# A change to a kernel

A Trainium2 kernel in raw Bass. Each change is traced through the code before it is run; then its result is given, and at the end why.

## The inputs

The reference program's inputs, by name, type and shape:

~~~text
x: float32 [3327, 256]
adj: float32 [3327, 3327]
L0_gnn_W: float32 [256, 256]
L0_gnn_We: float32 [8, 1]
L0_gnn_be: float32 [8]
L0_gnn_a_src: float32 [8, 32]
L0_gnn_a_dst: float32 [8, 32]
L0_gnn_Wr: float32 [256, 256]
L0_gnn_br: float32 [256]
L0_ffn_ln1_w: float32 [256]
L0_ffn_ln2_w: float32 [256]
L0_ffn_wq: float32 [256, 256]
L0_ffn_wk: float32 [128, 256]
L0_ffn_wv: float32 [128, 256]
L0_ffn_wo: float32 [256, 256]
L0_ffn_router_w: float32 [8, 256]
L0_ffn_w1: float32 [8, 682, 256]
L0_ffn_w2: float32 [8, 256, 682]
L0_ffn_w3: float32 [8, 682, 256]
~~~

## The kernel

This version passes the check below. Parts that the changes do not touch are left out, as marked.

~~~python
from contextlib import ExitStack
import numpy as np
import concourse.bass as bass
from concourse import mybir
F32 = mybir.dt.float32
F32R = mybir.dt.float32r
U32 = mybir.dt.uint32
I32 = mybir.dt.int32
ALU = mybir.AluOpType
ACT = mybir.ActivationFunctionType
AX_X = mybir.AxisListType.X
P = 128
N = 3327
NT = -(-N // P)
NP = NT * P
C = 256
KC = C // P
GH, GD = 8, 32
ROW = C + GH
Q4 = 4
QW = NP // Q4
SLOTS = 16
CAND = Q4 * 8
EPS = 1e-5
ROUNDS = NP // 8
FAR = float(2 ** 20)
LOW = -1e30
HD = 64
NQK = 6
QKV = (NQK + 2) * HD
SCALE = HD ** -0.5
EPS_RMS = 1e-6
NE = 8
HID = 682
HH = HID // 2
KH = -(-HID // P)
LIST = (2 * NP + NE * (P - 1)) // P + (2 * NP + NE * (P - 1)) // P % 2
ZW = LIST * C // 16
def zero(v):
    return isinstance(v, int) and v == 0
def tiles(eng, body):
    for b in range(2):
        body(0, b)
    with eng.Fori(1, NT // 2) as i:
        for b in range(2):
            body(i, b)
def fours(eng, body):
    for b in range(4):
        body(0, b)
    with eng.Fori(1, NT // 4) as i:
        for b in range(4):
            body(i, b)
    for b in range(NT % 4):
        body(NT // 4, b)
def rounds(eng, body, last=NT // 2):
    body(1)
    with eng.Fori(2, last) as i:
        body(i)
def spread(nc, link, stats, mean, diff, raw, var, done):
    m0, v0, m1, v1 = (stats[:, :, k] for k in (1, 2, 4, 5))
    link(nc.vector.tensor_tensor(mean, m0, m1, ALU.add))
    link(nc.vector.tensor_scalar(mean, mean, 0.5, None, ALU.mult))
    link(nc.vector.tensor_tensor(diff, m0, m1, ALU.subtract))
    link(nc.vector.scalar_tensor_tensor(diff, diff, 0.25, diff, ALU.mult, ALU.mult))
    link(nc.vector.tensor_tensor(raw, v0, v1, ALU.add))
    link(nc.vector.scalar_tensor_tensor(raw, raw, 1.0 / C, diff, ALU.mult, ALU.add))
    nc.vector.tensor_scalar(var, raw, EPS, None, ALU.add).then_inc(done, 1)
def table(nc, d, s):
    with ExitStack() as ctx:
        sb = lambda name, shape, dt=F32: ctx.enter_context(nc.sbuf_tensor(name, shape, dt))
        pb = lambda name: ctx.enter_context(nc.psum_tensor(name, [P, 512], F32))
        sem = lambda name: ctx.enter_context(nc.semaphore(name))
        wcat = sb("wcat", [P, KC, C + 2 * GH])
        wnat = sb("wnat", [P, KC, C])
        ablk = sb("ablk", [P, KC, 2 * GH])
        wrT = sb("wrT", [P, KC, C])
        br = sb("br", [P, C])
        be = sb("be", [P, GH])
        xn = [sb(f"xn{b}", [P, C]) for b in range(2)]
        xnT = [sb(f"xnT{b}", [P, KC, P]) for b in range(2)]
        hs = [sb(f"hs{b}", [P, ROW + GH]) for b in range(2)]
        stats = sb("stats", [P, NT, 6])
        mean, diff, var, rstd = (sb(n, [P, NT]) for n in ("mean", "diff", "var", "rstd"))
        psT = pb("psT")
        psH, psR = ([pb(f"ps{n}{b}") for b in range(2)] for n in "HR")
        psW = pb("psW")[:, 0:KC * 2 * GH].rearrange("p (k n) -> p k n", k=KC)
# ... lines 87 to 92 stand in the diff
        varred = sem("varred")
        rooted = sem("rooted")
        xn_ready = sem("xn_ready")
        xnT_ps = sem("xnT_ps")
        xnT_ready = sem("xnT_ready")
        proj = sem("proj")
        hs_ready = sem("hs_ready")
        based = sem("based")
        step = sem("step")
# ... lines 102 to 109 stand in the diff
            def store(i, b):
                sp.wait_ge(hs_ready, 2 * i + b + 1)
                sp.dma_start(d.table[bass.ds(i * (2 * P) + b * P, P), :], hs[b][:, 0:ROW]).then_inc(table_out[b], 16)
            tiles(sp, store)
            sp.wait_ge(based, NT)
            sp.dma_start(d.base[:, :].rearrange("(t p) c -> p t c", p=P), s.x1[:, :, :]).then_inc(s.base_out, 16)
            for b in range(2):
                sp.wait_ge(table_out[b], 16 * (NT // 2))
        @block.gpsimd
        def _(pool):
            for b in range(3):
                nc.gpsimd.memset(s.rows[b][:, :, :], 0.0)
        @block.scalar
        def _(act):
            for dst, src in ((wnat, d.w), (wcat[:, :, 0:C], d.wT), (wrT, d.wrT)):
                act.dma_start(dst[:, :, :], src[:, :].rearrange("(k p) n -> p k n", p=P)).then_inc(weights_in, 16)
            act.dma_start(ablk[:, :, :], d.ablk[:, :].rearrange("(k p) n -> p k n", p=P)).then_inc(weights_in, 16)
            act.dma_start(s.ident[:, :], d.ident[:, :]).then_inc(weights_in, 16)
            act.dma_start(be[:, :], d.be[:, :]).then_inc(small_in, 16)
            act.dma_start(br[:, :], d.br[:, :]).then_inc(small_in, 16)
            act.wait_ge(fold_ps, 1)
            act.wait_ge(weights_in, 80)
            nc.scalar.activation(wcat[:, :, C:C + 2 * GH], psW[:, :, :], ACT.Copy).then_inc(fold_sb, 1)
            act.wait_ge(varred, 1)
            nc.scalar.activation(var[:, :], var[:, :], ACT.Sqrt).then_inc(rooted, 1)
            def copy_x(t, b):
                act.wait_ge(xnT_ps, t + 1)
                if not zero(t) and not (b == 1 and isinstance(t, int)):
                    act.wait_ge(proj, t - 1)
                nc.scalar.activation(xnT[b][:, :, :].rearrange("p k n -> p (k n)"), psT[:, 0:C], ACT.Copy).then_inc(xnT_ready, 1)
            def copy_h(i, b):
                act.wait_ge(proj, 2 * i + b + 1)
                if not zero(i):
                    act.wait_ge(table_out[b], 16 * i)
                    act.wait_ge(based, 2 * i + b - 1)
                nc.scalar.activation(hs[b][:, :], psH[b][:, 0:ROW + GH], ACT.Copy).then_inc(hs_ready, 1)
            copy_x(0, 0)
            copy_x(1, 1)
            copy_h(0, 0)
            def both(i):
                copy_x(2 * i, 0)
                copy_h(i - 1, 1)
                copy_x(2 * i + 1, 1)
                copy_h(i, 0)
            rounds(act, both)
            copy_h(NT // 2 - 1, 1)
        @block.tensor
        def _(pe):
            pe.wait_ge(weights_in, 80)
            for k in range(KC):
                for o in range(KC):
                    last = nc.tensor.matmul(psW[:, k, :], wnat[:, o, k * P:(k + 1) * P], ablk[:, o, :],
                                            start=(o == 0), stop=(o == KC - 1), skip_group_check=True)
            last.then_inc(fold_ps, 1)
            pe.wait_ge(fold_sb, 1)
            def turn(t, b):
                pe.wait_ge(xn_ready, t + 1)
                if not zero(t):
                    pe.wait_ge(xnT_ready, t)
                for k in range(KC):
                    last = nc.tensor.transpose(psT[:, k * P:(k + 1) * P], xn[b][:, k * P:(k + 1) * P], s.ident[:, :])
                last.then_inc(xnT_ps, 1)
            def project(i, b):
                t = 2 * i + b
                pe.wait_ge(xnT_ready, t + 1)
                if not zero(i):
                    pe.wait_ge(hs_ready, t - 1)
                    pe.wait_ge(based, t - 1)
                for ps, w in ((psH[b], wcat), (psR[b], wrT)):
                    n = w.shape[2]
                    for k in range(KC):
                        last = nc.tensor.matmul(ps[:, 0:n], xnT[b][:, k, :], w[:, k, :], start=(k == 0), stop=(k == KC - 1))
                last.then_inc(proj, 1)
            turn(0, 0)
            turn(1, 1)
            project(0, 0)
            def both(i):
                turn(2 * i, 0)
                project(i - 1, 1)
                turn(2 * i + 1, 1)
                project(i, 0)
            rounds(pe, both)
            project(NT // 2 - 1, 1)
        @block.vector
        def _(dve):
            at = [0]
            def link(ins):
# ... lines 197 to 206 stand in the diff
            dve.wait_ge(rooted, 1)
            link(nc.vector.reciprocal(rstd[:, :], var[:, :]))
            dve.wait_ge(small_in, 32)
            def norm(t, b):
                if not (isinstance(t, int) and t < 2):
                    dve.wait_ge(xnT_ps, t - 1)
                nc.vector.tensor_scalar(xn[b][:, :], s.x1[:, t, :], mean[:, bass.ds(t, 1)], rstd[:, bass.ds(t, 1)],
                                        ALU.subtract, ALU.mult).then_inc(xn_ready, 1)
            def base(t, b):
                dve.wait_ge(xn_ready, t + 1)
                nc.vector.tensor_tensor(s.x1[:, t, :], s.x1[:, t, :], br[:, :], ALU.add).then_inc(step, 1)
                dve.wait_ge(step, at[0] + t + 1)
                dve.wait_ge(hs_ready, t + 1)
                nc.vector.tensor_tensor(s.x1[:, t, :], s.x1[:, t, :], psR[b][:, 0:C], ALU.add)
                nc.vector.tensor_tensor(s.ssrc[:, t, :], hs[b][:, ROW:ROW + GH], be[:, :], ALU.add).then_inc(based, 1)
            norm(0, 0)
            norm(1, 1)
            with dve.Fori(0, NT // 2 - 1) as i:
                for b in range(2):
                    norm(2 * i + b + 2, b)
                    base(2 * i + b, b)
            for b in range(2):
                base(NT - 2 + b, b)
def build_crowded(s):
    def crowded(eng):
        return eng.value_load(s.crowded[0:1, 0:1], min_val=0, max_val=1)
    return crowded
def entries(nc, d, s):
    with ExitStack() as ctx:
        sb = lambda name, shape, dt=F32: ctx.enter_context(nc.sbuf_tensor(name, shape, dt))
        sem = lambda name: ctx.enter_context(nc.semaphore(name))
        iota = sb("iota", [P, CAND])
        qoff = sb("qoff", [P, CAND])
        cval = sb("cval", [P, CAND])
        cval2 = sb("cval2", [P, CAND])
        cidx = sb("cidx", [P, CAND], U32)
        cidf = sb("cidf", [P, CAND])
        pos = sb("pos", [P, SLOTS], U32)
        posf = sb("posf", [P, SLOTS])
        pick = sb("pick", [P, SLOTS, CAND])
        idf = sb("idf", [P, SLOTS])
        gone = sb("gone", [P, SLOTS])
        over = sb("over", [P, NT, Q4 + 1])
        overm = sb("overm", [P, 1])
        overall = sb("overall", [P, 1])
        best = [sb(f"best{b}", [P, SLOTS]) for b in range(3)]
        cols = [sb(f"cols{b}", [P, SLOTS], U32) for b in range(3)]
        z = [sb(f"z{b}", [P, SLOTS, GH]) for b in range(3)]
        vw = sb("vw", [P, SLOTS, GH])
        low = sb("low", [P, SLOTS])
        top = sb("top", [P, GH])
        total = sb("total", [P, GH])
        psA = ctx.enter_context(nc.psum_tensor("psA", [P, 512], F32))
        consts_in = sem("econsts_in")
        searched = sem("searched")
        named = sem("named")
        turn = sem("turn")
        gathered = [sem(f"gathered{b}") for b in range(3)]
        scored = sem("scored")
        raised = sem("raised")
        weighted = sem("weighted")
        summed = sem("summed")
        added = sem("added1")
        search_step = sem("search_step")
        weigh_step = sem("weigh_step")
        tick = sem("search_tick")
        over_one = sem("over_one")
        over_all = sem("over_all")
        block = ctx.enter_context(nc.Block())
        def threes(eng, body):
            for b in range(3):
                body(0, b)
            with eng.Fori(1, NT // 3) as i:
                for b in range(3):
                    body(i, b)
            for b in range(NT % 3):
                body(NT // 3, b)
        @block.sync
        def _(sp):
            for dst, src in ((s.we, d.we), (iota, d.iota), (qoff, d.qoff)):
# ... lines 287 to 290 left out
            with sp.Fori(1, NT // 3) as i:
# ... lines 292 to 296 left out
        def _(pool):
            def gather(i, b):
                t = 3 * i + b
                if not zero(i):
                    pool.wait_ge(summed, t - 2)
                    pool.sem_inc(turn, 1)
                pool.wait_ge(named, t + 1)
                pool.sem_inc(turn, 1)
                for k in range(SLOTS):
                    pool.indirect_dma_start(s.rows[b][:, k, :], None, d.table[:, :],
                                            bass.IndirectOffsetOnAxis(cols[b][:, k:k + 1], 0),
                                            bounds_check=NP - 1, oob_is_err=False).then_inc(gathered[b], 16)
# ... lines 309 to 327 left out
        def _(dve):
# ... lines 329 to 331 left out
            def step(i, b, search=True, weigh=True):
# ... lines 333 to 339 left out
                if search:
# ... lines 341 to 346 left out
                    dve.sem_inc(tick, 1)
# ... lines 348 to 350 left out
                    nc.vector.tensor_copy(over[:, t, 0:Q4], cval[:, :].rearrange("p (q e) -> p q e", e=8)[:, :, 7])
                    for q in range(Q4):
                        ins = nc.vector.max_index(cidx[:, 8 * q:8 * q + 8], cval[:, 8 * q:8 * q + 8], s.adj[b][:, q * QW:(q + 1) * QW])
                    ins.then_inc(searched, 1)
                    nc.vector.max(values[:, 0:8], cval[:, :]).then_inc(search_step, 1)
                if weigh:
                    zb = z[ob][:, :, :]
                    zh = zb.rearrange("p s h -> p h s")
                    each = lambda a: a.unsqueeze(1).to_broadcast([P, SLOTS, GH])
                    slot = lambda a: a.unsqueeze(2).to_broadcast([P, SLOTS, GH])
                    if not zero(o):
                        dve.wait_ge(weighted, o)
                    nc.vector.tensor_scalar(low[:, :], older[:, :], 0.0, LOW, ALU.is_le, ALU.mult)
                    nc.vector.tensor_tensor(vw[:, :, :], slot(older[:, :]), each(s.we[:, :]), ALU.mult).then_inc(weigh_step, 1)
                if search:
                    found(5)
                    nc.vector.tensor_scalar(gone[:, 0:8], values[:, 0:8], 0.0, FAR, ALU.is_le, ALU.mult)
                    nc.vector.match_replace(cval2[:, :], values[:, 0:8], cval[:, :], -3e38).then_inc(search_step, 1)
                    nc.vector.max_index(pos[:, 0:8], values[:, 0:8], cval[:, :]).then_inc(search_step, 1)
                if weigh:
                    dve.wait_ge(gathered[ob], 16 * SLOTS * (oi + 1))
                    nc.vector.tensor_tensor(zb, s.rows[ob][:, :, C:ROW], each(s.ssrc[:, bass.ds(o, 1), :].rearrange("p a h -> p (a h)")), ALU.add).then_inc(weigh_step, 1)
                if search:
                    found(7)
                    nc.vector.tensor_copy(posf[:, 0:8], pos[:, 0:8]).then_inc(search_step, 1)
                    nc.vector.max(values[:, 8:16], cval2[:, :]).then_inc(search_step, 1)
                if weigh:
                    weighed(2)
                    nc.vector.tensor_tensor(zb, zb, vw[:, :, :], ALU.add).then_inc(weigh_step, 1)
                if search:
                    found(9)
                    nc.vector.tensor_scalar(gone[:, 8:16], values[:, 8:16], 0.0, FAR, ALU.is_le, ALU.mult)
                    nc.vector.max_index(pos[:, 8:16], values[:, 8:16], cval2[:, :]).then_inc(search_step, 1)
                if weigh:
                    weighed(3)
                    nc.vector.scalar_tensor_tensor(zb, zb, 0.2, zb, ALU.mult, ALU.max).then_inc(weigh_step, 1)
                if search:
                    if zero(t):
                        dve.wait_ge(consts_in, 48)
                    found(10)
                    nc.vector.tensor_copy(posf[:, 8:16], pos[:, 8:16]).then_inc(search_step, 1)
                    nc.vector.tensor_tensor(cidf[:, :], cidx[:, :], qoff[:, :], ALU.add).then_inc(search_step, 1)
                if weigh:
                    weighed(4)
                    nc.vector.tensor_tensor(zb, zb, slot(low[:, :]), ALU.add).then_inc(weigh_step, 1)
                if search:
                    wide = [P, SLOTS, CAND]
                    found(12)
                    nc.vector.tensor_tensor(pick[:, :, :], iota[:, :].unsqueeze(1).to_broadcast(wide),
                                            posf[:, :].unsqueeze(2).to_broadcast(wide), ALU.is_equal).then_inc(search_step, 1)
                if weigh:
                    weighed(5)
                    nc.vector.tensor_reduce(top[:, :], zh, AX_X, ALU.max).then_inc(weigh_step, 1)
                if search:
                    found(13)
                    nc.vector.tensor_tensor(pick[:, :, :], pick[:, :, :], cidf[:, :].unsqueeze(1).to_broadcast(wide), ALU.mult).then_inc(search_step, 1)
                if weigh:
                    weighed(6)
                    nc.vector.tensor_tensor(zb, zb, each(top[:, :]), ALU.subtract).then_inc(scored, 1)
                if search:
                    found(14)
                    nc.vector.tensor_reduce(idf[:, :], pick[:, :, :], AX_X, ALU.add).then_inc(search_step, 1)
                if weigh:
                    dve.wait_ge(raised, o + 1)
                    nc.vector.tensor_reduce(total[:, :], zh, AX_X, ALU.add).then_inc(weigh_step, 1)
                if search:
                    found(15)
                    nc.vector.tensor_tensor(cols[b][:, :], idf[:, :], gone[:, :], ALU.add).then_inc(named, 1)
                    nc.vector.tensor_copy(over[:, t, Q4:Q4 + 1], values[:, SLOTS - 1:SLOTS])
                if weigh:
                    weighed(7)
                    nc.vector.reciprocal(total[:, :], total[:, :]).then_inc(weigh_step, 1)
                    weighed(8)
                    nc.vector.tensor_tensor(zb, zb, each(total[:, :]), ALU.mult).then_inc(weigh_step, 1)
                    h = s.rows[ob][:, :, 0:C].rearrange("p s (h d) -> p s h d", d=GD)
                    weighed(9)
                    nc.vector.tensor_tensor(h, h, zb.unsqueeze(3).to_broadcast([P, SLOTS, GH, GD]), ALU.mult).then_inc(weighted, 1)
            def add(t):
                dve.wait_ge(summed, t + 1)
                nc.vector.tensor_tensor(s.x1[:, t, :], s.x1[:, t, :], psA[:, 0:C], ALU.add).then_inc(added, 1)
# ... lines 431 to 441 stand in the diff
            step(1, 2)
            add(2)
            with dve.Fori(2, NT // 3) as i:
                for b in range(3):
                    step(i, b)
                    add(3 * i + b - 3)
            for t in range(NT // 3 * 3, NT + 2):
                step(t // 3, t % 3, search=t < NT)
                add(t - 3)
            nc.vector.tensor_reduce(overm[:, :], over[:, :, :].rearrange("p t q -> p (t q)"), AX_X, ALU.max).then_inc(over_one, 1)
            add(NT - 1)
            dve.wait_ge(over_all, 1)
            nc.vector.tensor_scalar(s.crowded[:, :], overall[:, :], 0.0, None, ALU.is_gt)
def general(nc, d, s):
    with ExitStack() as ctx:
        sb = lambda name, shape, dt=F32: ctx.enter_context(nc.sbuf_tensor(name, shape, dt))
        sem = lambda name: ctx.enter_context(nc.semaphore(name))
        row = sb("grow", [P, NP])
        rows = sb("grows", [P, 8, ROW])
        best = sb("gbest", [P, 8])
        found = sb("gfound", [P, 8], U32)
        foundf = sb("gfoundf", [P, 8])
        cols = sb("gcols", [P, 8], U32)
        low, there = sb("glow", [P, 8]), sb("gthere", [P, 8])
        z = sb("gz", [P, 9, GH])
        peak, newpeak, total, part = (sb(n, [P, GH]) for n in ("gpeak", "gnewpeak", "gtotal", "gpart"))
        acc, add = sb("gacc", [P, C]), sb("gadd", [P, C])
        row_in = sem("grow_in")
        base_in = sem("gbase_in")
        crowded = build_crowded(s)
        found_ready = sem("gfound_ready")
        tick = sem("gtick")
        ptick = sem("gptick")
        gathered = sem("ggathered")
        scored = sem("gscored")
        raised = sem("graised")
        tiled = sem("gtiled")
        step = sem("ggstep")
        block = ctx.enter_context(nc.Block())
        @block.sync
        def _(sp):
            with sp.If(crowded(sp) > 0):
                sp.dma_start(s.x1[:, :, :], d.base[:, :].rearrange("(t p) c -> p t c", p=P)).then_inc(base_in, 16)
                with sp.Fori(0, NT) as t:
                    sp.wait_ge(tiled, t + 1)
                    sp.dma_start(row[:, :], d.adj[bass.ds(t * P, P), :]).then_inc(row_in, 16)
        @block.gpsimd
        def _(pool):
            with pool.If(crowded(pool) > 0):
                with pool.Fori(0, NT * ROUNDS) as n:
                    pool.wait_ge(found_ready, n + 1)
                    pool.sem_inc(ptick, 1)
                    for k in range(8):
                        pool.indirect_dma_start(rows[:, k, :], None, d.table[:, :],
                                                bass.IndirectOffsetOnAxis(cols[:, k:k + 1], 0),
                                                bounds_check=NP - 1, oob_is_err=False).then_inc(gathered, 16)
        @block.scalar
        def _(act):
            with act.If(crowded(act) > 0):
                with act.Fori(0, NT * ROUNDS) as n:
                    act.wait_ge(scored, n + 1)
                    nc.scalar.activation(z[:, :, :], z[:, :, :], ACT.Exp).then_inc(raised, 1)
        @block.vector
        def _(dve):
            with dve.If(crowded(dve) > 0):
                nc.vector.memset(rows[:, :, :], 0.0).then_inc(tiled, 1)
                dve.wait_ge(base_in, 16)
                dve.sem_inc(tick, 1)
                PER, TILE = 24, 6
                with dve.Fori(0, NT) as t:
                    def link(k, ins):
                        ins.then_inc(step, 1)
                        dve.wait_ge(step, t * (PER * ROUNDS + TILE) + (PER * ROUNDS if k > 3 else 0) + k)
                    dve.wait_ge(tiled, t + 1)
                    link(1, nc.vector.memset(peak[:, :], LOW))
                    link(2, nc.vector.memset(total[:, :], 0.0))
                    link(3, nc.vector.memset(acc[:, :], 0.0))
                    dve.wait_ge(row_in, 16 * (t + 1))
                    dve.sem_inc(tick, 1)
                    with dve.Fori(0, ROUNDS) as r:
                        now = [0]
                        def chain(ins):
                            now[0] += 1
                            ins.then_inc(step, 1)
                            dve.wait_ge(step, t * (PER * ROUNDS + TILE) + 3 + PER * r + now[0])
                            dve.sem_inc(tick, 1)
# ... lines 528 to 568 left out
                    link(6, nc.vector.tensor_tensor(s.x1[:, t, :], s.x1[:, t, :], acc[:, :], ALU.add))
                    dve.sem_inc(tick, 1)
                    nc.vector.bn_stats(s.stats[:, t, :], s.x1[:, t, :]).then_inc(tiled, 1)
def qkv(nc, d, s):
    with ExitStack() as ctx:
        sb = lambda name, shape, dt=F32: ctx.enter_context(nc.sbuf_tensor(name, shape, dt))
        pb = lambda name: ctx.enter_context(nc.psum_tensor(name, [P, 512], F32))
        sem = lambda name: ctx.enter_context(nc.semaphore(name))
# ... lines 577 to 593 left out
        step = sem("qstep")
# ... lines 595 to 604 left out
        def lagged(eng, one, two, three):
# ... lines 606 to 617 left out
            with eng.Fori(2, NT // 2 - 1) as i:
# ... lines 619 to 626 left out
        def _(pool):
            with pool.Fori(0, NT) as t:
                at = bass.ds(t * P, P)
                pool.wait_ge(stored, t + 1)
                pool.sem_inc(s.turn, 1)
# ... lines 632 to 635 left out
                pool.sem_inc(s.turn, 1)
# ... lines 637 to 696 left out
        def _(dve):
            at = [0]
            def link(ins):
                at[0] += 1
                ins.then_inc(step, 1)
                dve.wait_ge(step, at[0])
            nc.vector.memset(s.v[:, :, :, HD:HD + 1], 1.0)
            spread(nc, link, s.stats, mean[:, :], diff[:, :], raw[:, :], var[:, :], varred)
# ... lines 705 to 714 left out
            def scale(t, b):
                nc.vector.tensor_scalar(s.x2[:, t, :], s.x1[:, t, :], mean[:, bass.ds(t, 1)], rstd[:, bass.ds(t, 1)],
# ... lines 717 to 722 left out
            def rope(i, b):
                t = 2 * i + b
                now = [0]
                def chain(ins, wait=True):
                    now[0] += 1
                    ins.then_inc(step, 1)
                    if wait:
                        dve.wait_ge(step, base + PER * t + now[0])
# ... lines 731 to 734 left out
                half = HD // 2
# ... lines 736 to 738 left out
                chain(nc.vector.tensor_tensor(cross[:, :, 0:half], src[:, :, half:HD], wide(sin[:, t, 0:half], half), ALU.mult), False)
                chain(nc.vector.tensor_tensor(cross[:, :, half:HD], src[:, :, 0:half], wide(sin[:, t, half:HD], half), ALU.mult))
# ... lines 741 to 750 left out
            with dve.Fori(1, NT // 2 - 1) as i:
# ... lines 752 to 754 left out
def attend(nc, d, s):
    with ExitStack() as ctx:
        sb = lambda name, shape, dt=F32: ctx.enter_context(nc.sbuf_tensor(name, shape, dt))
        pb = lambda name: ctx.enter_context(nc.psum_tensor(name, [P, 512], F32))
        sem = lambda name: ctx.enter_context(nc.semaphore(name))
# ... lines 760 to 803 left out
        turn = sem("aturn")
# ... lines 805 to 809 left out
        def whole(eng, body):
            body(0, 0)
            body(0, 1)
            with eng.Fori(1, PAIRS // 2 - 1) as i:
# ... lines 814 to 820 left out
        def others(eng, u, item, first=None):
            if not zero(u):
                (first or item)(1, 0, u)
            if not short(u, PAIRS) or u >= 2:
                with eng.Fori(1, u) as j:
# ... lines 826 to 837 left out
        def _(pool):
            def keys(n, pair):
                for a in range(4):
                    if not zero(n):
                        pool.wait_ge(s_ps[a], n)
                        pool.sem_inc(turn, 1)
                    nc.gpsimd.tensor_copy(kb[a][:, :], s.kT[a % 2][:, bass.ds(pair * W + a // 2 * P, P)]).then_inc(k_ready[a], 1)
            def queries(i, b):
                w = 2 * i + b
                for other, x in ((0, 0), (0, 1), (1, 0), (1, 1)):
                    if x == 0:
                        pool.wait_ge(high_ready, 4 * w + 2 * other + 2)
                        pool.sem_inc(turn, 1)
# ... lines 851 to 855 left out
                pool.sem_inc(turn, 1)
# ... lines 857 to 859 left out
            def pair_of_tiles(i, b):
                u, n = 2 * i + b, items(i, b)
                keys(n, u)
                if not short(u, 0):
                    for a in range(4):
                        pool.wait_ge(k_ready[a], n + 1)
                    pool.sem_inc(turn, 1)
# ... lines 867 to 1126 left out
def route(nc, d, s):
    with ExitStack() as ctx:
        sb = lambda name, shape, dt=F32: ctx.enter_context(nc.sbuf_tensor(name, shape, dt))
        pb = lambda name: ctx.enter_context(nc.psum_tensor(name, [P, 512], F32))
        sem = lambda name: ctx.enter_context(nc.semaphore(name))
        ln2 = sb("ln2", [P, C])
        routerT = sb("routerT", [P, KC, NE])
        before = sb("before", [P, P])
# ... lines 1135 to 1164 left out
        turn = sem("rturn")
        sent = [sem(f"sent{b}") for b in range(4)]
        step = sem("rstep")
        block = ctx.enter_context(nc.Block())
        def lagged(eng, one, two):
# ... lines 1170 to 1175 left out
            with eng.Fori(1, NT // 2 - 1) as i:
# ... lines 1177 to 1189 left out
        def _(pool):
            pool.wait_ge(placed, 1)
            def body(i, b):
                t = 4 * i + b
                pool.wait_ge(again, t + 1)
                pool.sem_inc(turn, 1)
# ... lines 1196 to 1239 left out
        def _(dve):
            at = [0]
            def link(ins):
                at[0] += 1
                ins.then_inc(step, 1)
                dve.wait_ge(step, at[0])
# ... lines 1246 to 1251 left out
            def normal(t, b, done):
                if done is flat_ready:
                    nc.vector.tensor_tensor(s.x1[:, t, :], s.x1[:, t, :], s.x2[:, t, :], ALU.add)
# ... lines 1255 to 1260 left out
            with dve.Fori(1, NT // 2) as i:
# ... lines 1262 to 1307 left out
            dve.sem_inc(placed, 1)
# ... lines 1309 to 1317 left out
def experts(nc, d, s):
    with ExitStack() as ctx:
        sb = lambda name, shape, dt=F32: ctx.enter_context(nc.sbuf_tensor(name, shape, dt))
        pb = lambda name: ctx.enter_context(nc.psum_tensor(name, [P, 512], F32))
        sem = lambda name: ctx.enter_context(nc.semaphore(name))
# ... lines 1323 to 1332 left out
        x_in = [sem(f"ex_in{b}") for b in range(2)]
# ... lines 1334 to 1345 left out
        def pairs(eng, body):
            for b in range(2):
                body(b, b)
            with eng.Fori(1, LIST // 2) as i:
# ... lines 1350 to 1352 left out
        def _(sp):
            for b in range(2):
                sp.dma_start(xs[b][:, :], d.list_x[b * P:(b + 1) * P, :]).then_inc(x_in[b], 16)
            with sp.Fori(1, LIST // 2) as i:
                for b in range(2):
                    sp.wait_ge(x_ps, 2 * i + b - 1)
                    sp.dma_start(xs[b][:, :], d.list_x[bass.ds(i * (2 * P) + b * P, P), :]).then_inc(x_in[b], 16)
        @block.gpsimd
        def _(pool):
            def body(n, b):
                pool.wait_ge(y_ready, n + 1)
                pool.sem_inc(s.turn, 1)
# ... lines 1365 to 1369 left out
        def _(pe):
            pe.wait_ge(s.weights_in, 32 * NE)
            def turn_x(n, b, i):
                pe.wait_ge(x_in[b], 16 * (i + 1))
# ... lines 1374 to 1403 left out
                    last = nc.tensor.matmul(psY[:, 0:C], hT[:, k * P:(k + 1) * P],
                                            s.w2[:, bass.ds(e, 1), k, :].rearrange("p a n -> p (a n)"),
                                            start=(k == 0), stop=(k == KH - 1))
                last.then_inc(y_ps, 1)
            def expert(n):
                return pe.value_load(s.owner[0:1, bass.ds(n, 1)], min_val=0, max_val=NE - 1)
            turn_x(0, 0, 0)
            ups(0, expert(0))
            turn_x(1, 1, 0)
            turn_h(0)
            ups(1, expert(1))
            down(0, expert(0))
            with pe.Fori(1, LIST // 2) as i:
                for b in range(2):
                    n = 2 * i + b
                    turn_x(n, b, i)
                    turn_h(n - 1)
                    ups(n, expert(n))
                    down(n - 1, expert(n - 1))
            turn_h(LIST - 1)
            down(LIST - 1, expert(LIST - 1))
        @block.scalar
        def _(act):
            def body(n, b):
                act.wait_ge(x_ps, n + 1)
                if not zero(n):
                    act.wait_ge(up[1], n)
                nc.scalar.activation(xT[:, :], psT[:, 0:C], ACT.Copy).then_inc(x_ready, 1)
                if not zero(n):
                    copy_h(n - 1)
                for z in range(2):
                    act.wait_ge(up[z], n + 1)
                    if not zero(n):
                        act.wait_ge(h_ready[z], n)
                    nc.scalar.activation(gate[z][:, :], psA[z][:, 0:HH], ACT.Silu).then_inc(gated[z], 1)
            def copy_h(n):
                act.wait_ge(h_ps[0], n + 1)
                if not zero(n):
                    act.wait_ge(y_ps, n)
                nc.scalar.activation(hT[:, 0:T3], psH[0][:, 0:T3], ACT.Copy).then_inc(hT_ready[0], 1)
            pairs(act, body)
            copy_h(LIST - 1)
        @block.vector
        def _(dve):
            nc.vector.memset(h[:, HID:KH * P], 0.0)
            def copy_h(n):
                dve.wait_ge(h_ps[1], n + 1)
                if not zero(n):
                    dve.wait_ge(y_ps, n)
                nc.vector.tensor_copy(hT[:, T3:2 * T3], psH[1][:, 0:T3]).then_inc(hT_ready[1], 1)
            def copy_y(n, b, i):
                dve.wait_ge(y_ps, n + 1)
                if not zero(i):
                    dve.wait_ge(y_out[b], 16 * i)
                nc.vector.tensor_copy(ys[b][:, :], psY[:, 0:C]).then_inc(y_ready, 1)
            def hidden(n):
                for z in range(2):
                    dve.wait_ge(gated[z], n + 1)
                    if not zero(n):
                        dve.wait_ge(h_ps[1], n)
                    nc.vector.tensor_tensor(h[:, z * HH:(z + 1) * HH], gate[z][:, :], psB[z][:, 0:HH], ALU.mult).then_inc(h_ready[z], 1)
            hidden(0)
            copy_h(0)
            hidden(1)
            copy_y(0, 0, 0)
            def both(i):
                copy_h(2 * i - 1)
                hidden(2 * i)
                copy_y(2 * i - 1, 1, i - 1)
                copy_h(2 * i)
                hidden(2 * i + 1)
                copy_y(2 * i, 0, i)
            rounds(dve, both, LIST // 2)
            copy_h(LIST - 1)
            copy_y(LIST - 1, 1, LIST // 2 - 1)
def finish(nc, d, s):
    with ExitStack() as ctx:
        sb = lambda name, shape, dt=F32: ctx.enter_context(nc.sbuf_tensor(name, shape, dt))
        sem = lambda name: ctx.enter_context(nc.semaphore(name))
        got = [[sb(f"got{b}{k}", [P, C]) for k in range(2)] for b in range(4)]
        where = [sb(f"fwhere{b}", [P, 2], U32) for b in range(4)]
        out = [sb(f"out{b}", [P, C]) for b in range(4)]
        named = sem("fnamed")
        turn = sem("fturn")
        fetched = [sem(f"fetched{b}") for b in range(4)]
        added = sem("added")
        ready = sem("fready")
        out_sent = [sem(f"out_sent{b}") for b in range(4)]
        block = ctx.enter_context(nc.Block())
        @block.gpsimd
        def _(pool):
            def body(i, b):
                t = 4 * i + b
                if not zero(i):
                    pool.wait_ge(ready, t - 3)
                    pool.sem_inc(turn, 1)
                pool.wait_ge(named, t + 1)
                pool.sem_inc(turn, 1)
                for k in range(2):
                    pool.indirect_dma_start(got[b][k][:, :], None, d.list_y[:, :],
                                            bass.IndirectOffsetOnAxis(where[b][:, k:k + 1], 0),
                                            bounds_check=LIST * P - 1, oob_is_err=False).then_inc(fetched[b], 16)
            fours(pool, body)
        @block.scalar
        def _(act):
            def body(i, b):
                if not zero(i):
                    act.wait_ge(fetched[b], 32 * i)
                nc.scalar.activation(where[b][:, :], s.where[:, 4 * i + b, :], ACT.Copy).then_inc(named, 1)
            fours(act, body)
        @block.vector
        def _(dve):
            def body(i, b):
                t = 4 * i + b
                dve.wait_ge(fetched[b], 32 * (i + 1))
                if not zero(i):
                    dve.wait_ge(out_sent[b], 16 * i)
                nc.vector.scalar_tensor_tensor(got[b][0][:, :], got[b][0][:, :], s.share[:, t, 0:1], s.x1[:, t, :],
                                               ALU.mult, ALU.add).then_inc(added, 1)
                dve.wait_ge(added, t + 1)
                nc.vector.scalar_tensor_tensor(out[b][:, :], got[b][1][:, :], s.share[:, t, 1:2], got[b][0][:, :],
                                               ALU.mult, ALU.add).then_inc(ready, 1)
            fours(dve, body)
        @block.sync
        def _(sp):
            def body(i, b):
                t = 4 * i + b
                sp.wait_ge(ready, t + 1)
                sp.dma_start(d.out[bass.ds(i * (4 * P) + b * P, P), :], out[b][:, :]).then_inc(out_sent[b], 16)
            fours(sp, body)
            for b in range(4):
                sp.wait_ge(out_sent[b], 16 * (NT // 4 + (b < NT % 4)))
class Named:
    pass
def build(nc, d):
    with ExitStack() as ctx:
        sb = lambda name, shape, dt=F32: ctx.enter_context(nc.sbuf_tensor(name, shape, dt))
        s = Named()
        s.ident = sb("ident", [P, P])
        s.x1 = sb("x1", [P, NT, C])
        s.stats = sb("rowstats", [P, NT, 6])
        s.squares = sb("squares", [P, NT])
        s.where = sb("where", [P, NT, 2], U32)
        s.share = sb("share", [P, NT, 2])
        s.owner = sb("owners", [P, LIST], I32)
        s.weights_in = ctx.enter_context(nc.semaphore("expert_weights_in"))
        s.turn = ctx.enter_context(nc.semaphore("store_turn"))
        s.crowded = sb("crowded", [P, 1], I32)
        with ExitStack() as inner:
            sbi = lambda name, shape, dt=F32: inner.enter_context(nc.sbuf_tensor(name, shape, dt))
            s.rows = [sbi(f"rows{b}", [P, SLOTS, ROW]) for b in range(3)]
            s.base_out = ctx.enter_context(nc.semaphore("base_out"))
            s.adj = [sbi(f"adj{b}", [P, NP]) for b in range(3)]
            s.adj_in = [ctx.enter_context(nc.semaphore(f"adj_in{b}")) for b in range(3)]
            s.ssrc = sbi("ssrc", [P, NT, GH])
            s.we = sbi("we", [P, GH])
            table(nc, d, s)
            entries(nc, d, s)
            general(nc, d, s)
        s.x2 = sb("x2", [P, NT, C])
        with ExitStack() as inner:
            sbi = lambda name, shape, dt=F32: inner.enter_context(nc.sbuf_tensor(name, shape, dt))
            s.qT = sbi("qT", [P, 2, NP])
            s.kT = [sbi(f"kT{x}", [P, NP], F32R) for x in range(2)]
            s.v = sbi("v", [P, NT, 2, HD + 1])
            qkv(nc, d, s)
            attend(nc, d, s)
        s.w13 = sb("w13", [P, NE, KC, 2 * HID])
        s.w2 = sb("w2", [P, NE, KH, C])
        route(nc, d, s)
        experts(nc, d, s)
        finish(nc, d, s)
def kernel(x, adj, **w):
    import concourse.bacc as bacc
    from concourse.bass_utils import run_bass_kernel_spmd
    w = {k[3:]: np.asarray(v) for k, v in w.items()}
    x, adj = np.asarray(x), np.asarray(adj)
    xp = np.zeros((NP, C), np.float32)
    xp[:N] = x
    ap = np.zeros((NP, NP), np.float32)
    ap[:N, :N] = adj
    ap[np.arange(N, NP), np.arange(N, NP)] = 1.0
# ... lines 1586 to 1602 left out
    freq = np.outer(np.arange(NP, dtype=np.float32), 1.0 / 10000.0 ** (np.arange(0, HD, 2, dtype=np.float32) / HD))
# ... lines 1604 to 1620 left out
    d.table = nc.dram_tensor("table", (NP, ROW), F32, kind="Internal").ap()
    d.base = nc.dram_tensor("base", (NP, C), F32, kind="Internal").ap()
    d.list_x = nc.dram_tensor("list_x", (LIST * P, C), F32, kind="Internal").ap()
    d.list_y = nc.dram_tensor("list_y", (LIST * P, C), F32, kind="Internal").ap()
    d.out = nc.dram_tensor("out", (NP, C), F32, kind="ExternalOutput").ap()
# ... lines 1626 to 1628 left out
~~~

## The check

Each version is built for the chip and then run in the instruction-level simulator with its race detector on. The run must end, and the outputs must be finite and agree with the reference within bounds. A version can fail by a data race, a semaphore race, a deadlock, NaN or inf, wrong values, a read of memory that it has not written, or a refusal by the build. The simulator fills memory that was never written with NaN and refuses most reads of bytes that still belong to an earlier tile.

## Change 1, to the kernel above

~~~diff
--- before.py
+++ after.py
@@ -87,6 +87,7 @@
         weights_in = sem("weights_in")
         small_in = sem("small_in")
         x_in = sem("x_in")
+        tick = sem("table_tick")
         table_out = [sem(f"table_out{b}") for b in range(2)]
         fold_ps = sem("fold_ps")
         fold_sb = sem("fold_sb")
@@ -102,8 +103,9 @@
         block = ctx.enter_context(nc.Block())
         @block.sync
         def _(sp):
-            sp.dma_start(s.x1[:, 0:2, :], d.x[0:2 * P, :].rearrange("(t p) c -> p t c", p=P)).then_inc(x_in, 16)
-            sp.dma_start(s.x1[:, 2:NT, :], d.x[2 * P:NP, :].rearrange("(t p) c -> p t c", p=P)).then_inc(x_in, 16)
+            for half in range(2):
+                t = half * NT // 2
+                sp.dma_start(s.x1[:, t:t + NT // 2, :], d.x[t * P:(t + NT // 2) * P, :].rearrange("(t p) c -> p t c", p=P)).then_inc(x_in, 16)
             sp.wait_ge(x_in, 32)
             for b in range(3):
                 sp.dma_start(s.adj[b][:, :], d.adj[b * P:(b + 1) * P, :]).then_inc(s.adj_in[b], 16)
@@ -197,10 +199,11 @@
                 at[0] += 1
                 ins.then_inc(step, 1)
                 dve.wait_ge(step, at[0])
-            dve.wait_ge(x_in, 32)
-            with dve.Fori(0, NT // 2) as i:
-                for b in range(2):
-                    nc.vector.bn_stats(stats[:, 2 * i + b, :], s.x1[:, 2 * i + b, :]).then_inc(step, 1)
+            for half in range(2):
+                dve.wait_ge(x_in, 16 * (half + 1))
+                dve.sem_inc(tick, 1)
+                for t in range(half * NT // 2, (half + 1) * NT // 2):
+                    nc.vector.bn_stats(stats[:, t, :], s.x1[:, t, :]).then_inc(step, 1)
             at[0] += NT
             dve.wait_ge(step, at[0])
             spread(nc, link, stats, mean[:, :], diff[:, :], var[:, :], var[:, :], varred)
@@ -431,11 +434,12 @@
                 dve.wait_ge(added, t + 2)
                 dve.sem_inc(tick, 1)
                 nc.vector.bn_stats(s.stats[:, t, :], s.x1[:, t, :])
-            dve.wait_ge(s.base_out, 16)
             step(0, 0, weigh=False)
             step(0, 1, weigh=False)
             step(0, 2)
             step(1, 0)
+            dve.wait_ge(s.base_out, 16)
+            dve.sem_inc(tick, 1)
             add(0)
             step(1, 1)
             add(1)
~~~

### Trace

1. The diff, hunk by hunk.
 - Hunk 1 adds a semaphore `tick` ("table_tick") in `table`.
 - Hunk 2 changes the load of `s.x1`. It was tiles 0..1 and then 2..NT-1. It becomes two halves cut at `t = half * NT // 2`. Both transfers increment `x_in` by 16.
 - Hunk 3 replaces the vector wait `x_in >= 32` and the `Fori` of `bn_stats` with two Python halves. Half 0 waits for 16, half 1 waits for 32, and each wait is followed by `dve.sem_inc(tick, 1)`. It touches `stats`, `s.x1`, `step`, `x_in` and `tick`.
 - Hunk 4 moves `dve.wait_ge(s.base_out, 16)` in `entries` from before `step(0, 0, ...)` to before `add(0)` and adds a `sem_inc` on the `tick` of `entries`.

2. Shapes of the new loads. N = 3327 gives NT = -(-3327 // 128) = 26 and NP = 3328. For `half = 0`, t = 0 and the slice is tiles 0..12, DRAM rows 0..1663. For `half = 1`, `1 * 26 // 2` is 13 and the slice is tiles 13..25, rows 1664..3327. Every tile is covered once, and the source view `p t c` is [128, 13, 256], as is the destination. No out-of-bounds access arises and no tile is missing.

3. Counts in the vector block. Half 0 runs t = 0..12 and half 1 runs t = 13..25, so `step` gets 26 increments. Then `at[0] += NT` makes 26 and the wait is `step >= 26`, which all 26 `bn_stats` together meet. `spread` continues with `link` at 27 and so on. The later `at[0] + t + 1` in `base` depends on the same totals as before. The arithmetic closes.

4. The semaphore `tick` in `table`. It is created by `sem("table_tick")` before the block and is incremented twice by the vector queue. No printed line of `table` waits on it, so its value cannot block or release anything. It adds no data and no buffer space. In `entries` the name `tick` already exists as `search_tick`, and the added increment is on the vector queue like the others. The left-out lines 329 to 339 might use it in a wait, but the printed ones do not.

5. Is every byte of `stats` written before `spread` reads it? Entries 0..12 come from half 0 and 13..25 from half 1. The `step >= 26` wait stands between them and `spread`. This closes.

6. The moved `base_out` wait. The transfer that increments it reads `s.x1` into `d.base` and is issued in `table` after `based >= NT`. Which vector writes of `s.x1` come first in `entries`? `step` writes `cidx`, `values`, `low`, `vw`, `gone`, `cval2`, `z`, `pos`, `posf`, `cidf`, `pick`, `top`, `idf`, `cols`, `over`, `total` and `s.rows`, in the printed lines. `s.x1` is written only in `add`, by `s.x1 + psA`. In the new order the steps `(0,0)`, `(0,1)`, `(0,2)`, `(1,0)` run, then the wait for 16, then `add(0)`. The first writer still stands behind the wait.

7. Does anything else lean on the earlier position? `general` reads `d.base` in its own block. The vector queue has passed `base_out >= 16` before its `entries` block ends, so that reader is covered as before. Memory freed by `table` (such as `hs`) is not a source of the base transfer, whose source is the persistent `s.x1`. The stores from `hs` are drained by the `table_out[b]` waits. The moved wait can be met because the transfer depends only on work in `table`, so it brings no deadlock.

8. Other readers of the load. The sync queue waits for `x_in >= 32` before loading `s.adj`, so it waits for both transfers. `norm` reads `s.x1[:, t, :]` on the vector queue, after that queue's own wait for 32. These are sound.

9. The new wait for 16. The lines are `sp.dma_start(s.x1[:, t:t + NT // 2, :], ...).then_inc(x_in, 16)` twice in succession, with no wait on the sync queue between them. The vector queue then runs `dve.wait_ge(x_in, 16 * (half + 1))` with half = 0, that is `x_in >= 16`. Which increments can bring the value to 16? The outer size is 128 partitions, so each transfer runs on 16 DMA engines and each engine posts +1. The Trainium skill's "DMA: Bandwidth & Descriptors" states that completion is not FIFO per issuing engine, and that with two transfers in flight on one semaphore a wait for the earlier count can be met by the later transfer's early engines.

10. A concrete schedule. Engines 0..14 finish their share of half 0 and post 15. Engine 0 then finishes its share of half 1 and posts the sixteenth. The value is 16 while engine 15's share of half 0, partitions 92..95 and 124..127, is still landing. `bn_stats(stats[:, 0, :], s.x1[:, 0, :])` reads all 128 partitions of tile 0 at that point. Is there another line that orders the read behind the first transfer? The vector queue has no earlier wait in this block, `tick` is waited on by nobody, and the sync wait for 32 does not concern the vector queue. Nothing closes it.

11. Comparison with other waits on shared counts. `weights_in >= 80` covers five transfers, `small_in >= 32` covers two, and `gathered[ob] >= 16 * SLOTS * (oi + 1)` covers a full round of one buffer. Each waits for the total of what is in flight. The old `x_in >= 32` had the same form. Only the new wait takes an intermediate value that either transfer's increments can meet.

12. Weighing. The bounds, the `step` totals and the moved `base_out` wait hold. The wait `x_in >= 16` with two unordered increments of 16 outstanding is ambiguous on every schedule, whatever the transfer timing. The unordered read of `s.x1` is its consequence, so a data race is the second possible label. The forecast is that the race detector refuses the wait on `x_in` as a semaphore race, at the first vector instruction group of `table`.

Verdict before the run: it fails with a semaphore race (chance of passing: 7 in 100).

### Result

The version failed with a semaphore race.

~~~text
SemaphoreRace: DVE (I-267) waits for semaphore $108 x_in >= 16, which can be met by SP (I-52) (incremented it to 16) and also by SP (I-53) (incremented it to 32): on hardware the wait may pass after either.
~~~

## Trying a fix

Step 9 found this fault. SP's I-52 and I-53 are the two half loads, which raise `x_in` to 16 and 32; DVE's I-267 waits for 16. A repair must give each load its own semaphore, which keeps the early start on the first half.

~~~diff
--- before.py
+++ after.py
@@ -87,5 +87,5 @@
         weights_in = sem("weights_in")
         small_in = sem("small_in")
-        x_in = sem("x_in")
+        x_in = [sem(f"x_in{b}") for b in range(2)]
         tick = sem("table_tick")
         table_out = [sem(f"table_out{b}") for b in range(2)]
@@ -106,6 +106,7 @@
             for half in range(2):
                 t = half * NT // 2
-                sp.dma_start(s.x1[:, t:t + NT // 2, :], d.x[t * P:(t + NT // 2) * P, :].rearrange("(t p) c -> p t c", p=P)).then_inc(x_in, 16)
-            sp.wait_ge(x_in, 32)
+                sp.dma_start(s.x1[:, t:t + NT // 2, :], d.x[t * P:(t + NT // 2) * P, :].rearrange("(t p) c -> p t c", p=P)).then_inc(x_in[half], 16)
+            for half in range(2):
+                sp.wait_ge(x_in[half], 16)
             for b in range(3):
                 sp.dma_start(s.adj[b][:, :], d.adj[b * P:(b + 1) * P, :]).then_inc(s.adj_in[b], 16)
@@ -201,5 +202,5 @@
                 dve.wait_ge(step, at[0])
             for half in range(2):
-                dve.wait_ge(x_in, 16 * (half + 1))
+                dve.wait_ge(x_in[half], 16)
                 dve.sem_inc(tick, 1)
                 for t in range(half * NT // 2, (half + 1) * NT // 2):
~~~

Each semaphore now has one load and one increment of 16, so a wait for 16 means that this half has landed. SP and DVE each wait on both, so the old cover for the `s.adj` loads and for `norm` remains. The patch adds one semaphore. The remaining risk is a fault that the first stop hid, likely around the moved `base_out` wait, whose neighbours include left-out lines; the printed ones show no write of `s.x1` before `add(0)`. Chance of passing: 90 in 100.

The patched version stopped with an error in the simulator.

~~~text
RuntimeError: Attempt to update semaphore #123 out_sent2 but uncleared and last updated by step
~~~

### A second try, on top of the first

The first fault is gone; the patch fell short on the stock of semaphores. Before it `x_in` was #108, and 14 more up to `step` put `step` at #122. The split moved `step` to #123, the number in the message. `finish` then gives it to `out_sent2`, uncleared. `step` is the last semaphore entered in `table`, so it is freed first, and likely the fresh numbers end at `out_sent1`. `out_sent2` and `out_sent3` are then the two too many: one from change 1's `tick`, one from the split. A repair has to save two in `table`. DVE alone raises `tick` and nobody waits on it, so `step` can take those increments. `small_in` and `weights_in` are both raised by ACT's loads and awaited only in full, so one can hold all seven.

~~~diff
--- before.py
+++ after.py
@@ -86,7 +86,5 @@
         psW = pb("psW")[:, 0:KC * 2 * GH].rearrange("p (k n) -> p k n", k=KC)
         weights_in = sem("weights_in")
-        small_in = sem("small_in")
         x_in = [sem(f"x_in{b}") for b in range(2)]
-        tick = sem("table_tick")
         table_out = [sem(f"table_out{b}") for b in range(2)]
         fold_ps = sem("fold_ps")
@@ -129,8 +127,8 @@
             act.dma_start(ablk[:, :, :], d.ablk[:, :].rearrange("(k p) n -> p k n", p=P)).then_inc(weights_in, 16)
             act.dma_start(s.ident[:, :], d.ident[:, :]).then_inc(weights_in, 16)
-            act.dma_start(be[:, :], d.be[:, :]).then_inc(small_in, 16)
-            act.dma_start(br[:, :], d.br[:, :]).then_inc(small_in, 16)
+            act.dma_start(be[:, :], d.be[:, :]).then_inc(weights_in, 16)
+            act.dma_start(br[:, :], d.br[:, :]).then_inc(weights_in, 16)
             act.wait_ge(fold_ps, 1)
-            act.wait_ge(weights_in, 80)
+            act.wait_ge(weights_in, 112)
             nc.scalar.activation(wcat[:, :, C:C + 2 * GH], psW[:, :, :], ACT.Copy).then_inc(fold_sb, 1)
             act.wait_ge(varred, 1)
@@ -159,5 +157,5 @@
         @block.tensor
         def _(pe):
-            pe.wait_ge(weights_in, 80)
+            pe.wait_ge(weights_in, 112)
             for k in range(KC):
                 for o in range(KC):
@@ -203,13 +201,13 @@
             for half in range(2):
                 dve.wait_ge(x_in[half], 16)
-                dve.sem_inc(tick, 1)
+                dve.sem_inc(step, 1)
                 for t in range(half * NT // 2, (half + 1) * NT // 2):
                     nc.vector.bn_stats(stats[:, t, :], s.x1[:, t, :]).then_inc(step, 1)
-            at[0] += NT
+            at[0] += NT + 2
             dve.wait_ge(step, at[0])
             spread(nc, link, stats, mean[:, :], diff[:, :], var[:, :], var[:, :], varred)
             dve.wait_ge(rooted, 1)
             link(nc.vector.reciprocal(rstd[:, :], var[:, :]))
-            dve.wait_ge(small_in, 32)
+            dve.wait_ge(weights_in, 112)
             def norm(t, b):
                 if not (isinstance(t, int) and t < 2):
~~~

`table` again holds as many semaphores as in the passing kernel, so `finish` should find fresh numbers. The seven ACT loads give 7 * 16 = 112, awaited by ACT, PE and DVE only in full, and issued before any ACT wait. `step` reaches 26 + 2 = 28 before `spread`, and `at[0]` carries the 2 into `link` and `base`. The main risks are a further fault hidden so far at the moved `base_out` wait, and that the reading of the reuse order is inferred. Chance of passing: 87 in 100.

The patched version passed the check.

The run confirms the three edits together: separate `x_in` semaphores, `small_in` merged into `weights_in`, and `tick` folded into `step`. It tests none alone. The tries put two needs too strictly. A separate semaphore for each load is one repair; SP could also wait for the first load before it issues the second. The two semaphores could also be saved outside `table`, or a number cleared before its reuse. The patched version was not run on a chip. The patch cures both faults and keeps both halves. It gives up one freedom: the fold in `table` now also waits for `be` and `br`. That the fresh numbers end at `out_sent1` rests partly on left-out semaphores, and no run shows it directly.

## Why change 1 failed

In the starting kernel the vector queue waited for 32, the total, which needs both loads of `s.x1`.

The deciding rule is in the Trainium skill's "DMA: Bandwidth & Descriptors": a transfer's 16 comes from up to 16 engines that finish independently, so with two transfers in flight on one semaphore the second's early increments can fill the first's count. It asks for one semaphore per in-flight slot.

The second fault is one of stock. The Trainium skill gives a NeuronCore 256 hardware semaphores, of which some are reserved, and every semaphore that a kernel names takes one of the rest. One that comes back from an earlier block with a count still on it, as `step` does here, has to be cleared before it serves under another name. The starting kernel passed with 16 semaphores in `table`, and the patched version passes with 16 again.

A chip could be harmed by the first fault: `bn_stats` could read partitions of half 0 that have not landed. That is the skill page's account; not run here.

The trace in hindsight. The forecast of the trace was right about the first fault, and steps 9 and 10 decided it. The schedule in step 10 adds up: 15 increments from half 0 and one from half 1 make 16, and partitions 92..95 and 124..127 are engine 15's in the skill page's swizzle. Step 4 weighed `tick` by its value and its data, and left out that it takes a semaphore from the stock; it also rested partly on left-out lines for the `tick` of `entries`. The results do not test the moved `base_out` wait by itself, but the patched version keeps it unchanged.

To carry over. When a wait for the total of several transfers on one semaphore is split into waits for partial counts, check whether a later transfer already in flight can supply the smaller count; if so, give each transfer its own semaphore, issue the later one only after the earlier one has completed, or keep the wait for the total. Then count the semaphores of the whole kernel, because even one that nobody waits on takes a number.
